# A change to a kernel

A Trainium2 kernel in raw Bass. Each change is traced through the code before it is run; then its result is given, and at the end why.

## The inputs

From the reference program:

~~~python
kernel_name = 'mk_prb_d2_jaxref_r8_58c9eb'
~~~

The reference program's inputs, by name, type and shape:

~~~text
L0_attn_hidden_states: float32 [2, 1024, 128]
L0_attn_q_w: float32 [768, 128]
L0_attn_k_w: float32 [768, 128]
L0_attn_v_w: float32 [192, 128]
L0_attn_a_w: float32 [6, 128]
L0_attn_b_w: float32 [6, 128]
L0_attn_g_w: float32 [192, 128]
L0_attn_o_w: float32 [128, 192]
L0_attn_conv_q_w: float32 [768, 4]
L0_attn_conv_k_w: float32 [768, 4]
L0_attn_conv_v_w: float32 [192, 4]
L0_attn_A_log: float32 [6]
L0_attn_dt_bias: float32 [6]
L0_attn_norm_weight: float32 [192]
L0_ffn_Wqkv: float32 [6, 128, 3072]
L0_ffn_q_scale: float32 [6, 64]
L0_ffn_k_scale: float32 [6, 64]
L0_ffn_Wo: float32 [6, 1024, 128]
L0_ffn_ln_g: float32 [6, 128]
L0_ffn_ln_b: float32 [6, 128]
L0_ffn_W1: float32 [6, 128, 682]
L0_ffn_b1: float32 [6, 682]
L0_ffn_W2: float32 [6, 341, 128]
L0_ffn_b2: float32 [6, 128]
L1_attn_Wq: float32 [128, 128]
L1_attn_bq: float32 [128]
L1_attn_Wk: float32 [128, 128]
L1_attn_bk: float32 [128]
L1_attn_Wv: float32 [128, 128]
L1_attn_bv: float32 [128]
L1_attn_Wo: float32 [128, 128]
L1_attn_bo: float32 [128]
L1_ffn_col_emb: float32 [16, 128]
L1_ffn_gate_w1: float32 [128, 64]
L1_ffn_gate_b1: float32 [64]
L1_ffn_gate_w2: float32 [64, 16]
L1_ffn_gate_b2: float32 [16]
L1_ffn_W_cols: float32 [16, 128, 32]
L1_ffn_b_cols: float32 [16, 32]
L1_ffn_proj_w: float32 [512, 128]
L1_ffn_proj_b: float32 [128]
L1_ffn_ln_g: float32 [128]
L1_ffn_ln_b: float32 [128]
~~~

## The kernel

This version passes the check below. Parts that the changes do not touch are left out, as marked.

~~~python
from contextlib import ExitStack
from dataclasses import dataclass
import numpy as np
import concourse.bass as bass
from concourse import mybir
F32 = mybir.dt.float32
BF16 = mybir.dt.bfloat16
I32 = mybir.dt.int32
ALU = mybir.AluOpType
ACT = mybir.ActivationFunctionType
AX = mybir.AxisListType.X
P = 128
BATCH, SEQ, D = 2, 1024, 128
NT = BATCH * SEQ // P
# ... lines 15 to 17 left out
def buffers(nc, ctx):
    taken = []
    def sb(name, shape, dt=F32):
        return ctx.enter_context(nc.sbuf_tensor(name, shape, dt))
    def ps(name, shape, dt=F32):
        return ctx.enter_context(nc.psum_tensor(name, shape, dt))
    def sem(name):
        taken.append(nc.alloc_semaphore(name))
        return taken[-1]
    def clear():
        if taken:
            nc.clear_and_free_semaphores(taken)
            nc.all_engine_barrier()
    ctx.callback(clear)
    return sb, ps, sem
RSQRT_STEPS = 15
def rsqrt(eng, y, x, tmp, low, shift, done, n, tick):
    def step(ins, k):
        ins.then_inc(done, 1)
        eng.wait_ge(done, n + k)
        eng.sem_inc(tick, 1)
    step(eng.tensor_scalar(x, x, shift, low, ALU.add, ALU.max), 1)
    step(eng.tensor_scalar(y.bitcast(I32), x.bitcast(I32), -0.5, float(0x5F3759DF), ALU.mult, ALU.add), 2)
    step(eng.tensor_scalar(x, x, -0.5, None, ALU.mult), 3)
    for i in range(3):
        step(eng.tensor_tensor(tmp, y, y, ALU.mult), 4 * i + 4)
        step(eng.tensor_tensor(tmp, tmp, x, ALU.mult), 4 * i + 5)
        step(eng.tensor_scalar(tmp, tmp, 1.5, None, ALU.add), 4 * i + 6)
        last = eng.tensor_tensor(y, tmp, y, ALU.mult)
        if i < 2:
            step(last, 4 * i + 7)
    last.then_inc(done, 1)
def normalise(nc, x, xn, xnT, ident, tag, begin_loads):
    GT = 4
    with ExitStack() as ctx:
        sb, ps, sem = buffers(nc, ctx)
        st = sb(tag + "_st", [P, NT, 6])
        mv = sb(tag + "_mv", [P, NT, 2])
        rstd = sb(tag + "_rstd", [P, NT])
        tmp = sb(tag + "_tmp", [P, NT])
        tp = [ps(f"{tag}_tp{i}", [P, GT, P]) for i in range(2)]
        st_rdy, mv_rdy, rs_rdy, xn_rdy, tp_done, xnT_rdy, tick = (sem(f"{tag}_{s}") for s in (
            "st_rdy", "mv_rdy", "rs_rdy", "xn_rdy", "tp_done", "xnT_rdy", "tick"))
        block = ctx.enter_context(nc.Block())
        @block.sync
        def _(sp):
            begin_loads(sp)
        @block.vector
        def _(dve):
            for t in range(NT):
                dve.bn_stats(st[:, t, :], x[:, t, :]).then_inc(st_rdy, 1)
            dve.wait_ge(st_rdy, NT)
            for t in range(NT):
                dve.bn_aggr(mv[:, t, :], st[:, t, :]).then_inc(mv_rdy, 1)
            dve.wait_ge(mv_rdy, NT)
            rsqrt(dve, rstd[:], mv[:, :, 1], tmp[:], 0.0, 1e-5, rs_rdy, 0, tick)
            dve.wait_ge(rs_rdy, RSQRT_STEPS)
            for t in range(NT):
                dve.tensor_scalar(xn[:, t, :], x[:, t, :], mv[:, t, 0:1], rstd[:, t:t + 1], ALU.subtract, ALU.mult).then_inc(xn_rdy, 1)
        @block.tensor
        def _(pe):
            for g in range(NT // GT):
                pe.wait_ge(xn_rdy, GT * g + GT)
                if g >= 2:
                    pe.wait_ge(xnT_rdy, g - 1)
                for k in range(GT):
                    mm = pe.transpose(tp[g % 2][:, k, :], xn[:, GT * g + k, :], ident[:])
                mm.then_inc(tp_done, 1)
        @block.scalar
        def _(act):
            for g in range(NT // GT):
# ... lines 89 to 100 stand in the diff
        rinv = sb("rinv", [P, 2 * GH, NT])
        cleared = sem("cleared")
        with ExitStack() as first:
            xnT = first.enter_context(nc.sbuf_tensor("xnT", [P, BATCH, KCONV - 1 + SEQ], F32))
            wsb, _, wsem = buffers(nc, first)
            w_qkv = wsb("d_w_qkv", [P, 2 * KD + VD])
            w_abg = wsb("d_w_abg", [P, 2 * GH + VD])
# ... lines 108 to 111 left out
            w_ld = wsem("d_w_ld")
            def load_weights(sp):
                for dst, src in ((w_qkv[:], dram["d_w_qkv"]), (w_abg[:], dram["d_w_abg"]), (w_conv[:], dram["d_w_conv"]),
                                 (dt_bias[:], dram["d_dt_bias"].broadcast_to([P, GH])),
                                 (a_log[:], dram["d_a_log"].broadcast_to([P, GH])), (tri[:], dram["d_tri"])):
                    sp.dma_start(dst, src).then_inc(w_ld, 16)
            with nc.Block() as block:
                @block.sync
                def _(sp):
                    load_inputs(sp)
                @block.gpsimd
                def _(pool):
                    pool.memset(xnT[:, :, 0:KCONV - 1], 0.0)
                    pool.memset(vT[:], 0.0).then_inc(cleared, 1)
                    pool.wait_ge(cleared, 1)
            normalise(nc, x, xn, lambda t, n: xnT[:, t // TB, KCONV - 1 + P * (t % TB):KCONV - 1 + P * (t % TB + n)], ident, "n0",
                      load_weights)
# ... lines 129 to 135 stand in the diff
NBLK = 2 * GH + len(VB)
LEVELS = 7
FIRST, LAST = 4, LEVELS - 1
BLK = 1 << FIRST
# ... lines 140 to 145 left out
def delta_inputs(nc, ident, xnT, qT, kT, vT, gate, beta, rinv, decay, weights):
    beta, logdecay = beta
    with ExitStack() as ctx:
        sb, ps, sem = buffers(nc, ctx)
        w_qkv, w_abg, w_conv, dt_bias, a_log, tri, w_ld = weights
# ... lines 151 to 166 left out
        init = sem("d_init")
# ... lines 168 to 185 left out
        tick = {e: sem(f"d_tick_{e}") for e in ("pe", "act", "dve", "pool")}
# ... lines 187 to 194 left out
        block = ctx.enter_context(nc.Block())
# ... lines 196 to 338 left out
        def _(pool):
            pool.wait_ge(ssq_rdy, 1)
            flat = rinv[:].rearrange("p f t -> p (f t)")
            rsqrt(pool, flat, ssq[:], rs_tmp[:], 0.0, 1e-6, rinv_step, 0, tick["pool"])
            pool.wait_ge(rinv_step, RSQRT_STEPS)
            pool.tensor_scalar(rinv[:, 0:GH, :], rinv[:, 0:GH, :], float(HK) ** -0.5, None, ALU.mult).then_inc(rinv_rdy, 1)
            pool.wait_ge(rinv_rdy, 1)
def delta_chunks(nc, spare, ident, identb, kqT, vT, gate, beta, logdecay, rinv, decay, dram):
    with ExitStack() as ctx:
        sb, ps, sem = buffers(nc, ctx)
# ... lines 349 to 397 left out
        TILE = 2 * BLK
        block = ctx.enter_context(nc.Block())
# ... lines 400 to 410 left out
        def heads(bank, n=P, k=HALF, at=0):
# ... lines 412 to 423 left out
        def _(sp):
            sp.dma_start(tri[:], dram["d_tri"]).then_inc(const_ld, 16)
            sp.dma_start(causal[:], dram["d_causal"]).then_inc(const_ld, 16)
            sp.dma_start(blocks[:], dram["d_blocks"][:, FIRST, :]).then_inc(const_ld, 16)
            sp.dma_start(eye[:], dram["ident"][0:BLK, 0:BLK].rearrange("(o i) c -> o i c", o=1).broadcast_to([PROBS, BLK, BLK]))\
              .then_inc(const_ld, 16)
            def blocks_in(m):
                sp.wait_ge(amt_rdy, PAIRS * m + PAIRS)
                if m >= 2:
                    sp.wait_ge(bm_ld, 16 * (m - 1))
                sp.dma_start(rows_of(lower_out[m % 2]), amt[m % AMT][:, :, 0, :]).then_inc(ao_done, 16)
                sp.wait_ge(ao_done, 16 * (m + 1))
                if m >= 2:
                    sp.wait_ge(bx_rdy, m - 1)
                sp.dma_start(bm[m % 2][:], diagonal_of(lower_out[m % 2])).then_inc(bm_ld, 16)
            def inverses_back(m):
                sp.wait_ge(bx_rdy, m + 1)
                if m >= 2:
                    sp.wait_ge(ic_rdy, m - 1)
                for h in range(GH):
                    sp.dma_start(inv16[m % 2][:, h, :], bx[m % 2][P // BLK * h:P // BLK * (h + 1), :, :]).then_inc(inv_ld[m % 2], 16)
            blocks_in(0)
            for m in range(UNITS):
                if has(m + 1):
                    blocks_in(m + 1)
                inverses_back(m)
# ... lines 450 to 785 left out
        def _(pool):
            def block_inverse(m, lo, hi):
# ... lines 788 to 791 left out
                if lo == 0:
                    pool.wait_ge(const_ld, 64)
# ... lines 794 to 803 left out
                if hi == BLK - 1:
                    pool.sem_inc(bx_rdy, 1)
# ... lines 806 to 821 left out
            for s in range(-3, UNITS + 1):
                if has(s - 1):
                    fade_state(s - 1)
                if has(s + 2):
# ... lines 826 to 907 stand in the diff
    causal = np.where(t < r, np.float32(NEG), np.float32(0))
# ... lines 909 to 911 left out
def pack_delta_weights(q_w, k_w, v_w, a_w, b_w, g_w, o_w, conv_q_w, conv_k_w, conv_v_w):
    w_qkv = np.ascontiguousarray(np.concatenate([q_w, k_w, v_w], 0).T)
    w_abg = np.ascontiguousarray(np.concatenate([a_w, b_w, g_w], 0).T)
    conv = np.zeros((NBLK * P, KCONV), np.float32)
    conv[0:2 * KD + VD] = np.concatenate([conv_q_w, conv_k_w, conv_v_w], 0)
    wo = np.zeros((len(VB) * P, D), np.float32)
# ... lines 918 to 920 left out
DEPTH, HEADS, DH, WIN = 6, 16, 64, 32
INNER = HEADS * DH
DFF = int(D * 4 * 2 / 3)
HP = HEADS // 2
NWIN = P // WIN
FB = [(0, 128), (128, 128), (256, DFF - 256)]
# ... lines 927 to 932 left out
NWC = C_B2 + 1
WPARTS = [(0, 1300), (1300, 2600), (2600, 3900), (3900, NWC)]
TILES = DEPTH * NT
GT = 4
GROUPS = TILES // GT
FIRST_SLOT, LAST_SLOT = -3, TILES + 5
RN = 2 * HEADS + GT
NEWTON = 14
def group_at(n, offset):
    k, r = divmod(n - 5 - offset, GT)
    return k if r == 0 and 0 <= k < GROUPS else None
# ... lines 944 to 950 stand in the diff
        wts = [sb(f"l_wts{i}", [P, NWC]) for i in range(2)]
# ... lines 952 to 954 left out
        sq = sb("l_sq", [P, 2, 512])
        ss = [sb(f"l_ss{i}", [P, RN]) for i in range(2)]
# ... lines 957 to 964 left out
        vw = [sb(f"l_vw{i}", [P, NWIN, 512]) for i in range(2)]
        mx = sb("l_mx", [P, HEADS])
        rs = [sb(f"l_rs{i}", [P, HEADS]) for i in range(2)]
        sd = sb("l_sd", [P, HEADS, 2 * WIN])
        pn = [sb(f"l_pn{i}", [P, HP, 2, 2 * WIN]) for i in range(2)]
        pT = sb("l_pT", [P, HP, P])
        oS = sb("l_oS", [P, 2, 512])
        oT = sb("l_oT", [P, HP, P])
        xt = sb("l_xt", [P, GT, D])
        st = sb("l_st", [P, GT, 6])
        mv = sb("l_mv", [P, GT, 2])
# ... lines 976 to 989 stand in the diff
        init = sem("l_init")
        h0_done, h0_rdy = sem("l_h0_done"), sem("l_h0_rdy")
        tab_rdy = sem("l_tab_rdy")
# ... lines 993 to 995 left out
        s_done, mx_rdy, sd_rdy, e_rdy, rs_sum, rs_rdy = (sem("l_" + s) for s in (
            "s_done", "mx_rdy", "sd_rdy", "e_rdy", "rs_sum", "rs_rdy"))
        v_done, v_rdy, vw_rdy = (sem("l_" + s) for s in ("v_done", "v_rdy", "vw_rdy"))
        pT_done, pT_rdy, pv_done, oS_rdy, oT_done, oT_rdy, y_done, h_rdy = (sem("l_" + s) for s in (
            "pT_done", "pT_rdy", "pv_done", "oS_rdy", "oT_done", "oT_rdy", "y_done", "h_rdy"))
        x_done, x_rdy, st_rdy, mv_rdy, var_rdy, xn_rdy, xnT_done, xnT_rdy = (sem("l_" + s) for s in (
# ... lines 1002 to 1006 left out
        block = ctx.enter_context(nc.Block())
        def w_of(m):
            return wts[(m // NT) % 2]
# ... lines 1010 to 1012 left out
        def group_cols(k):
# ... lines 1014 to 1027 stand in the diff
                             dram["l_scales"][layer:layer + 1].broadcast_to([P, 4 * DH])).then_inc(tab_ld[layer % 2], 16)
            def spread_values(m):
# ... lines 1030 to 1033 left out
                else:
                    sp.wait_ge(init, 2)
                for e in range(2):
                    r = DH * e
                    if m % TB:
                        sp.dma_start(vw[p][r:r + WIN, 0, :], vn[1 - p][P - WIN:P, e, :]).then_inc(vw_rdy, 16)
                    sp.dma_start(vw[p][r + WIN:r + DH, 0, :], vn[p][0:WIN, e, :]).then_inc(vw_rdy, 16)
                    sp.dma_start(vw[p][r:r + DH, 2, :], vn[p][WIN:WIN + DH, e, :]).then_inc(vw_rdy, 16)
                    if e == 0:
# ... lines 1043 to 1051 stand in the diff
                weights(1, part)
            for n in range(FIRST_SLOT, LAST_SLOT + 1):
                layer, t = n // NT + 1, n % NT
                if n >= NT and t == 0 and layer < DEPTH:
                    sp.wait_ge(rope_rdy, 4 * n)
                    tables(layer)
                if n >= NT and 6 <= t < 10 and layer < DEPTH:
                    sp.wait_ge(f_done, 4 * (layer - 1))
                    weights(layer, t - 6)
                if has(n + 1):
                    spread_values(n + 1)
        @block.tensor
        def _(pe):
# ... lines 1065 to 1071 stand in the diff
                        pe.wait_ge(f_rdy, k + 1)
                        if k % 2 == 1:
                            pe.wait_ge(side_rdy, k // 2 + 1)
                if i >= 2:
                    pe.wait_ge(sq_rdy, i - 1)
                    pe.wait_ge(rope_rdy, i - 1)
# ... lines 1078 to 1083 stand in the diff
                    elif m == 1:
                        pe.wait_ge(v_rdy, e + 1)
                    pe.matmul(O[e][:], cols(m), w_of(m)[:, C_V + 512 * e:C_V + 512 * e + 512],
# ... lines 1087 to 1092 stand in the diff
                              start=True, stop=False, skip_group_check=True)
            def scores(m, pairs):
# ... lines 1095 to 1109 left out
            def turn_probs(m, half):
                if half == 1:
                    pe.wait_ge(e_rdy, m + 1)
                    if m >= 1:
                        pe.wait_ge(oT_rdy, 2 * m)
# ... lines 1115 to 1177 left out
            def bank_free(n, bank):
                if has(n + 1):
                    pe.wait_ge(v_rdy, 2 * (n + 1) + bank + 1)
                else:
                    pe.wait_ge(oS_rdy, 2 * min(n, TILES) - 1 + bank)
            def group_in(n, k):
                b, c = group_cols(k)
                pe.wait_ge(h_rdy, GT * k + GT)
# ... lines 1186 to 1197 left out
            def gates(k, i):
                c0, cn = FB[i]
                c = C_W1 + DFF + c0
                pe.matmul(O[i % 2][0:cn, :], wts[(k // 4) % 2][:, c:c + cn], xnT[:], start=True, stop=True).then_inc(g_done, 1)
            def linears(k, i):
                c0, cn = FB[i]
                c = C_W1 + c0
                pe.matmul(O[(i + 1) % 2][0:cn, :], wts[(k // 4) % 2][:, c:c + cn], xnT[:], start=True, stop=True).then_inc(a_done, 1)
            def narrow(k):
                pe.wait_ge(u_rdy, 3 * k + 3)
                for f, (c0, cn) in enumerate(FB):
                    last = pe.matmul(O[0][:], wts[(k // 4) % 2][0:cn, C_W2 + D * f:C_W2 + D * f + D], u[0:cn, f, :],
                                     start=(f == 0), stop=(f == len(FB) - 1))
                last.then_inc(f_done, 1)
            def turn_back(n, k):
                pe.wait_ge(f_rdy, k + 1)
                bank_free(n, 1)
# ... lines 1215 to 1227 stand in the diff
                    pe.wait_ge(xnT_rdy, k + 1)
                    for i in range(2):
                        bank_free(n - 1, i)
# ... lines 1231 to 1236 stand in the diff
                    k = group_at(n, 3)
                    pe.wait_ge(gl_rdy, 3 * k + 1)
# ... lines 1239 to 1245 left out
                if has(n):
                    scores(n, range(HP))
                if has(n - 1):
                    turn_probs(n - 1, 1)
# ... lines 1250 to 1255 stand in the diff
                    turn_qk(n + 1, 0)
# ... lines 1257 to 1262 stand in the diff
                    turn_qk(n + 1, 3)
                if group_at(n, 0) is not None:
# ... lines 1265 to 1274 left out
                    linears(k, 2)
                if group_at(n, 4) is not None and group_at(n, 4) >= GROUPS - 4:
# ... lines 1277 to 1282 stand in the diff
        def _(act):
            def square(m, j):
# ... lines 1285 to 1288 left out
                act.activation(sq[:, j % 2, :], A[j % 2][:], ACT.Square).then_inc(sq_rdy, 1)
            def keep_pT(m, half):
# ... lines 1291 to 1293 left out
                act.activation(pT[:, 4 * half:4 * half + 4, :].rearrange("p a q -> p (a q)"), T[half][:], ACT.Copy).then_inc(pT_rdy, 1)
# ... lines 1295 to 1301 left out
            def keep_oT(m):
                if m >= 1:
                    act.wait_ge(y_done, m)
                for half in range(2):
                    act.wait_ge(oT_done, 2 * m + half + 1)
                    act.activation(oT[:, 4 * half:4 * half + 4, :].rearrange("p a q -> p (a q)"), T[half][:], ACT.Copy).then_inc(oT_rdy, 1)
            def keep_qkT(m, c):
# ... lines 1309 to 1319 left out
                act.activation(dst, src, ACT.Copy).then_inc(qkT_rdy, 1)
            def keep_v(m):
# ... lines 1322 to 1325 left out
                for e in range(2):
                    act.wait_ge(v_done, 2 * m + e + 1)
                    act.activation(vn[m % 2][:, e, :], O[e][:], ACT.Copy).then_inc(v_rdy, 1)
            def keep_x(k):
                act.wait_ge(x_done, k + 1)
                act.wait_ge(xn_rdy, k)
                act.activation(xt[:].rearrange("p a d -> p (a d)"), O[0][:], ACT.Copy).then_inc(x_rdy, 1)
            def keep_norm(k):
# ... lines 1334 to 1336 left out
                act.activation(xnT[:], O[0][:], ACT.Identity, scale=w[:, C_LN:C_LN + 1], bias=w[:, C_LN + 1:C_LN + 2]).then_inc(xnT_rdy, 1)
# ... lines 1338 to 1344 left out
            def gelu(k, i):
                cn = FB[i][1]
                act.wait_ge(g_done, 3 * k + i + 1)
                act.wait_ge(u_rdy, 3 * k)
                act.activation(gl[0:cn, i, :], O[i % 2][0:cn, :], ACT.Gelu,
                               bias=wts[(k // 4) % 2][0:cn, C_B1 + i:C_B1 + i + 1]).then_inc(gl_rdy, 1)
            banks = (T[0], T[1], O[0], O[1])
            for g in range(4):
# ... lines 1353 to 1364 stand in the diff
                    keep_pT(n - 1, 1)
# ... lines 1366 to 1371 stand in the diff
                    normed(n, group_at(n, 2))
                if has(n + 1):
                    keep_qkT(n + 1, 0)
# ... lines 1375 to 1380 stand in the diff
                    keep_qkT(n + 1, 3)
                if group_at(n, 0) is not None:
                    keep_x(group_at(n, 0))
                if group_at(n, 2) is not None:
                    k = group_at(n, 2)
                    if k % 4 == 0:
                        act.wait_ge(w_ld[(k // 4) % 2], w_need(k // 4))
# ... lines 1388 to 1393 stand in the diff
        def _(dve):
            def rope(m, j):
                i, p, t = 4 * m + j, m % 2, m % TB
# ... lines 1397 to 1403 stand in the diff
                    dve.wait_ge(qk_rdy, 4 * (m - 2) + j + 1)
                dve.tensor_tensor(rot_a[p][:, j, :].rearrange("p (a d) -> p a d", d=DH), src.rearrange("p (a d) -> p a d", d=DH),
                                  table[:, a, t:t + 1, :].to_broadcast([P, 8, DH]), ALU.mult)
# ... lines 1407 to 1409 left out
                sins = table[:, a + 1, t:t + 1, :].rearrange("p a (e d) -> p a e d", e=2)
# ... lines 1411 to 1416 left out
            def soft_shift(m):
                dve.wait_ge(s_done, m + 1)
                dve.tensor_reduce(mx[:], S[:], AX, ALU.max).then_inc(mx_rdy, 1)
# ... lines 1420 to 1424 left out
            def sums(m):
# ... lines 1426 to 1429 left out
                dve.reciprocal(rs[m % 2][:], rs[m % 2][:]).then_inc(rs_rdy, 1)
            def keep_outputs(m):
                dve.wait_ge(pv_done, m + 1)
                dve.wait_ge(rs_rdy, m + 1)
# ... lines 1434 to 1465 left out
            def product(k, i):
                cn = FB[i][1]
# ... lines 1468 to 1470 left out
                dve.scalar_tensor_tensor(u[0:cn, i, :], O[(i + 1) % 2][0:cn, :], wts[(k // 4) % 2][0:cn, C_B1 + 3 + i:C_B1 + 4 + i],
                                         gl[0:cn, i, :], ALU.add, ALU.mult).then_inc(u_rdy, 1)
            def feed_back(k):
# ... lines 1474 to 1489 left out
                else:
                    dve.scalar_tensor_tensor(H[up, b, c:c + 512], O[0][up, :], b2[up], H[up, b, c:c + 512], ALU.add, ALU.add)
                    dve.scalar_tensor_tensor(H[low, b, c + 1:c + 513], O[0][low, :], b2[low], H[low, b, c + 1:c + 513],
                                             ALU.add, ALU.add).then_inc(f_rdy, 1)
            def result(k):
# ... lines 1495 to 1515 stand in the diff
                if group_at(n, 1) is not None:
# ... lines 1517 to 1528 left out
                if group_at(n, 2) is not None:
# ... lines 1530 to 1535 stand in the diff
                    sums(n)
# ... lines 1537 to 1545 left out
        def _(pool):
# ... lines 1547 to 1568 left out
            def inverse_roots(n, m):
# ... lines 1570 to 1588 left out
                pool.sem_inc(rn_rdy, 1)
            def lone_roots(k):
# ... lines 1591 to 1603 left out
                pool.sem_inc(rn_rdy, 1)
            def table(layer, a):
# ... lines 1606 to 1614 stand in the diff
                    if (n + 1) % 2 == 0:
# ... lines 1616 to 1619 left out
                    inverse_roots(n, n + 2)
# ... lines 1621 to 1627 stand in the diff
    inv_freq = (np.float32(1.0) / np.float32(10000.0) ** (half / np.float32(DH))).astype(np.float32)
# ... lines 1629 to 1639 left out
    first = (np.arange(2)[None, :, None] == 1) & (np.arange(P)[:, None, None] < WIN) & (j < WIN)
    mask = np.where(out | first, np.float32(NEG), np.float32(0))
    return np.ascontiguousarray(tables), np.ascontiguousarray(mask)
def pack_local_weights(Wqkv, q_scale, k_scale, Wo, ln_g, ln_b, W1, b1, W2, b2):
    wts = np.zeros((DEPTH, P, NWC), np.float32)
# ... lines 1645 to 1649 left out
    for f, (c0, cn) in enumerate(FB):
# ... lines 1651 to 1657 left out
AH, AD = 16, D // 16
SPAN = 3 * P
QUADS, GROUP = 4, 4
VW, VS = 32, 16
RING = 3
def windowed_attention(nc, x, xn, xnT, ident, dram, load_mixture):
    with ExitStack() as ctx:
        sb, ps, sem = buffers(nc, ctx)
        w = sb("a_w", [P, 2 * QUADS + 1, D])
        wo = sb("a_wo", [P, D])
# ... lines 1668 to 1676 left out
        pT = [sb(f"a_pT{i}", [P, AH, SPAN]) for i in range(RING)]
# ... lines 1678 to 1701 left out
        block = ctx.enter_context(nc.Block())
# ... lines 1703 to 1713 left out
        def _(sp):
            load_mixture(sp)
# ... lines 1716 to 1831 left out
            def weights(t, h):
                c0, c1 = cols(t)
                if t >= RING:
                    past = t - RING
                    act.wait_ge(pv_done, 2 * (past + near(past)[1]) + (1 if h < AH // 2 else 2))
                act.wait_ge(t_done, AH * t + h + 1)
                act.activation(pT[t % RING][:, h, c0:c1], t_ps[(AH * t + h) % BANKS][:, c0:c1], ACT.Exp).then_inc(p_rdy, 1)
# ... lines 1839 to 1911 left out
        def _(pool):
            pool.memset(v[:], 1.0).then_inc(init, 1)
            pool.wait_ge(w_ld, LOADED)
            pool.tensor_tensor(x[:], x[:], row_b[:, 1:2, :].to_broadcast([P, NT, D]), ALU.add).then_inc(bo_rdy, 1)
            def clear(t, j):
                lo, hi = near(t)
                heads = slice(GROUP * j, GROUP * j + GROUP)
                pool.wait_ge(p_rdy, AH * t + GROUP * j + GROUP)
                if lo == -1:
                    part = pT[t % RING][:, heads, 0:P]
                    last = pool.affine_select(out=part, in_=part, pattern=[[0, GROUP], [1, P]], compare_op=ALU.is_ge, fill=0.0,
                                              base=0, channel_multiplier=-1)
                if hi == 1:
                    part = pT[t % RING][:, heads, 2 * P:3 * P]
                    last = pool.affine_select(out=part, in_=part, pattern=[[0, GROUP], [-1, P]], compare_op=ALU.is_ge, fill=0.0,
                                              base=0, channel_multiplier=1)
                last.then_inc(sel_rdy, 1)
            for t in range(NT):
                for j in range(QUADS):
                    clear(t, j)
# ... lines 1932 to 1962 left out
    sb, ps, sem = buffers(nc, ctx)
# ... lines 1964 to 1980 left out
def column_mixture(nc, x, xn, xnT, ident, dram, mixture):
    with ExitStack() as ctx:
        sb, ps, sem = buffers(nc, ctx)
# ... lines 1984 to 2000 left out
        var, rstd, rtm, shift, magic = (sb("m_" + n, [P, NT]) for n in ("var", "rstd", "rtm", "shift", "magic"))
# ... lines 2002 to 2004 left out
        yp = [ps(f"m_yp{i}", [P, 512]) for i in range(2)]
# ... lines 2006 to 2016 left out
        block = ctx.enter_context(nc.Block())
# ... lines 2018 to 2022 left out
        def _(sp):
            for g in range(NG):
                sp.wait_ge(out_rdy, g + 1)
                sp.dma_start(dram["out"].rearrange("(t p) d -> p t d", p=P)[:, 4 * g:4 * g + 4, :], x[:, 4 * g:4 * g + 4, :])\
                  .then_inc(stored, 16)
            sp.wait_ge(stored, 16 * NG)
        @block.tensor
        def _(pe):
            def project(n, lhs, m, g):
                if n >= 4:
                    pe.wait_ge(g_rdy, n - 3)
                pe.matmul(gp[n % 4][0:m, :], lhs, xnT[:, 512 * g:512 * g + 512], start=True, stop=True).then_inc(g_done, 1)
# ... lines 2035 to 2084 left out
        def _(act):
            act.wait_ge(loaded, LOADED)
            def column(n):
                g, c = (n - NG) // CB, (n - NG) % CB
                act.wait_ge(g_done, n + 1)
                act.activation(cT[:, c, 512 * g:512 * g + 512], gp[n % 4][:], ACT.Gelu, bias=bcol[:, c:c + 1]).then_inc(g_rdy, 1)
            for g in range(NG):
                act.wait_ge(g_done, g + 1)
                act.activation(hT[0:GATE_H, 512 * g:512 * g + 512], gp[g][0:GATE_H, :], ACT.Gelu, bias=bcol[0:GATE_H, CB:CB + 1])\
                   .then_inc(g_rdy, 1)
            for c in range(CB):
                column(NG + c)
            act.wait_ge(embT_done, 1)
            act.activation(embT[:], yp[0][:, 0:NCOL], ACT.Copy).then_inc(embT_rdy, 1)
            for c in range(CB):
                column(NG + CB + c)
            act.wait_ge(step, 1)
            act.activation(sg[:], sg[:], ACT.Exp, scale=-1.0).then_inc(act_step, 1)
            act.wait_ge(step, MIX_EX)
            act.activation(ex[:], ex[:], ACT.Exp).then_inc(act_step, 1)
            for n in range(NG + 2 * CB, NGELU):
                column(n)
            for g in range(NG):
                act.wait_ge(wT_done, g + 1)
                act.activation(wT[:, 512 * g:512 * g + 512], gp[g][:], ACT.Copy).then_inc(wT_rdy, 1)
            for a, (g0, g1) in enumerate(PARTS):
                act.wait_ge(shift_rdy, a + 1)
                for t in range(4 * g0, 4 * g1):
                    act.activation(y[:, t, :], y[:, t, :], ACT.Identity, bias=shift[:, t:t + 1], scale=rstd[:, t:t + 1]).then_inc(z_rdy, 1)
# ... lines 2114 to 2208 left out
        def _(pool):
            pool.wait_ge(ess_rdy, 1)
            rsqrt(pool, ers[:], ess[:], etm[:], 1e-24, 0.0, ers_step, 0, ptick)
            pool.wait_ge(ers_step, RSQRT_STEPS)
            pool.wait_ge(xss_rdy, 2)
            rsqrt(pool, xrs[:], xss[:], xtm[:], 1e-24, 0.0, xrs_step, 0, ptick)
            pool.wait_ge(loaded, LOADED)
            pool.wait_ge(xrs_step, RSQRT_STEPS)
            pool.tensor_tensor(xn[:], xn[:], row(0, NT), ALU.add).then_inc(biased, 1)
            pool.tensor_tensor(x[:], x[:], row(2, NT), ALU.add).then_inc(biased, 1)
# ... lines 2219 to 2226 left out
    block, col = np.arange(P)[:, None] // STRIP, np.arange(P)[:, None] % STRIP
    spread = (NCOL // CB * block + np.arange(P)[None, :] // NNEU == col).astype(np.float32)
    return spread, np.arange(NCOL, 0, -1, dtype=np.float32)[None]
def program(nc, dram):
    with ExitStack() as ctx:
        sb, ps, sem = buffers(nc, ctx)
        x = sb("x", [P, NT, D])
        xn = sb("xn", [P, NT, D])
        ident = sb("ident", [P, P])
        identb = sb("identb", [P, P], BF16)
        loaded = sem("loaded")
        def load_inputs(sp):
            for dst, src in ((x[:], dram["x"].rearrange("(t p) d -> p t d", p=P)), (ident[:], dram["ident"]),
# ... lines 2240 to 2247 stand in the diff
            windowed_attention(nc, x, xn, xnT, ident, dram, mixture.load)
            column_mixture(nc, x, xn, xnT, ident, dram, mixture)
def kernel(L0_attn_hidden_states, L0_attn_q_w, L0_attn_k_w, L0_attn_v_w, L0_attn_a_w, L0_attn_b_w, L0_attn_g_w, L0_attn_o_w,
# ... lines 2251 to 2258 left out
    A = np.ascontiguousarray
    bf16 = ml_dtypes.bfloat16
    w_qkv, w_abg, w_conv, wo = pack_delta_weights(*[A(a) for a in (
# ... lines 2262 to 2264 left out
    l_wts, l_scales = pack_local_weights(*[A(a) for a in (
# ... lines 2266 to 2283 left out
    dram = {k: nc.dram_tensor("in_" + k, a.shape, mybir.dt.from_np(a.dtype), kind="ExternalInput").ap() for k, a in arrays.items()}
    dram["out"] = nc.dram_tensor("result", (BATCH * SEQ, D), F32, kind="ExternalOutput").ap()
# ... lines 2286 to 2288 left out
~~~

## The check

Each version is built for the chip and then run in the instruction-level simulator with its race detector on. The run must end, and the outputs must be finite and agree with the reference within bounds. A version can fail by a data race, a semaphore race, a deadlock, NaN or inf, wrong values, a read of memory that it has not written, or a refusal by the build. The simulator fills memory that was never written with NaN and refuses most reads of bytes that still belong to an earlier tile.

## Change 1, to the kernel above

~~~diff
--- before.py
+++ after.py
@@ -89,12 +89,11 @@
                 act.wait_ge(tp_done, g + 1)
                 act.activation(xnT(GT * g, GT), tp[g % 2][:].rearrange("p t q -> p (t q)"), ACT.Copy).then_inc(xnT_rdy, 1)
             act.wait_ge(xnT_rdy, NT // GT)
-def gated_delta(nc, x, xn, ident, identb, dram, load_inputs):
+def gated_delta(nc, x, xn, gate, ident, identb, dram, load_inputs):
     with ExitStack() as ctx:
         sb, ps, sem = buffers(nc, ctx)
         kqT = sb("kqT", [P, 2, GH, BATCH * SEQ])
         vT = sb("vT", [P, len(VB), BATCH * SEQ])
-        gate = sb("gate", [P, NT, VD])
         beta = sb("beta", [P, NT, GH])
         logdecay = sb("logdecay", [P, NT, GH])
         decay = sb("decay", [P, 3, NT, GH])
@@ -129,7 +128,6 @@
             delta_inputs(nc, ident, xnT, kqT[:, 1], kqT[:, 0], vT, gate, (beta, logdecay), rinv, decay,
                          (w_qkv, w_abg, w_conv, dt_bias, a_log, tri, w_ld))
         delta_chunks(nc, x[:].rearrange("p t d -> p (t d)"), ident, identb, kqT, vT, gate, beta, logdecay, rinv, decay, dram)
-        delta_outputs(nc, x, ident, gate, dram)
 GH, HK, HV, KCONV = 6, 128, 32, 4
 KD, VD = GH * HK, GH * HV
 VB = [(0, 128), (128, VD - 128)]
@@ -826,82 +824,6 @@
                     block_inverse(s + 2, 0, BLK - 1)
                 if has(s - 1):
                     gated(s - 1)
-def delta_outputs(nc, x, ident, og, dram):
-    PAIR, QUAD = 2, 4
-    with ExitStack() as ctx:
-        sb, ps, sem = buffers(nc, ctx)
-        nw = sb("o_nw", [P, len(VB)])
-        wo = sb("o_wo", [P, len(VB), D])
-        sq = [sb(f"o_sq{i}", [P, VD]) for i in range(2)]
-        ms = sb("o_ms", [P, NT])
-        rstd = sb("o_rstd", [P, NT])
-        tmp = sb("o_tmp", [P, NT])
-        oT = [sb(f"o_oT{i}", [P, PAIR, len(VB), P]) for i in range(3)]
-        tp = [ps(f"o_tp{i}", [P, PAIR, len(VB), P]) for i in range(3)]
-        yp = [ps(f"o_yp{i}", [P, QUAD, D]) for i in range(NT // QUAD)]
-        x_ld, w_ld, wo_rdy, ms_rdy, rs_rdy, tp_done, oT_rdy, y_done, x_rdy, tick = (sem("o_" + s) for s in (
-            "x_ld", "w_ld", "wo_rdy", "ms_rdy", "rs_rdy", "tp_done", "oT_rdy", "y_done", "x_rdy", "tick"))
-        block = ctx.enter_context(nc.Block())
-        @block.sync
-        def _(sp):
-            sp.dma_start(wo[:], dram["d_wo"]).then_inc(w_ld, 16)
-            for c, (c0, cn) in enumerate(VB):
-                sp.dma_start(nw[0:cn, c:c + 1], dram["d_nw"][:, c0:c0 + cn].rearrange("o d -> d o")).then_inc(w_ld, 16)
-            sp.dma_start(x[:], dram["x"].rearrange("(t p) d -> p t d", p=P)).then_inc(x_ld, 16)
-        @block.vector
-        def _(dve):
-            for t in range(NT):
-                if t >= 2:
-                    dve.wait_ge(ms_rdy, t - 1)
-                dve.tensor_tensor_reduce(sq[t % 2][:], og[:, t, :], og[:, t, :], 1.0 / VD, 0.0, ALU.mult, ALU.add,
-                                         accum_out=ms[:, t:t + 1]).then_inc(ms_rdy, 1)
-            dve.wait_ge(rs_rdy, RSQRT_STEPS)
-            dve.wait_ge(x_ld, 16)
-            for t in range(NT):
-                dve.wait_ge(y_done, QUAD * (t // QUAD) + QUAD)
-                dve.scalar_tensor_tensor(x[:, t, :], yp[t // QUAD][:, t % QUAD, :], rstd[:, t:t + 1], x[:, t, :], ALU.mult, ALU.add)\
-                   .then_inc(x_rdy, 1)
-            dve.wait_ge(x_rdy, NT)
-        @block.gpsimd
-        def _(pool):
-            pool.wait_ge(w_ld, 16 * (1 + len(VB)))
-            for c, (c0, cn) in enumerate(VB):
-                pool.tensor_scalar(wo[0:cn, c, :], wo[0:cn, c, :], nw[0:cn, c:c + 1], None, ALU.mult).then_inc(wo_rdy, 1)
-            pool.wait_ge(ms_rdy, NT)
-            rsqrt(pool, rstd[:], ms[:], tmp[:], 0.0, 1e-5, rs_rdy, 0, tick)
-        @block.scalar
-        def _(act):
-            for u in range(NT // PAIR):
-                act.wait_ge(tp_done, u + 1)
-                if u >= 3:
-                    act.wait_ge(y_done, PAIR * (u - 2))
-                for c, (c0, cn) in enumerate(VB):
-                    last = act.activation(oT[u % 3][0:cn, :, c, :], tp[u % 3][0:cn, :, c, :], ACT.Copy)
-                last.then_inc(oT_rdy, 1)
-        @block.tensor
-        def _(pe):
-            def turn(u):
-                if u >= 3:
-                    pe.wait_ge(oT_rdy, u - 2)
-                for k in range(PAIR):
-                    for c, (c0, cn) in enumerate(VB):
-                        mm = pe.transpose(tp[u % 3][0:cn, k, c, :], og[:, PAIR * u + k, c0:c0 + cn], ident[:])
-                mm.then_inc(tp_done, 1)
-            def project(u):
-                pe.wait_ge(oT_rdy, u + 1)
-                for k in range(PAIR):
-                    t = PAIR * u + k
-                    for c, (c0, cn) in enumerate(VB):
-                        mm = pe.matmul(yp[t // QUAD][:, t % QUAD, :], oT[u % 3][0:cn, k, c, :], wo[0:cn, c, :], start=(c == 0),
-                                       stop=(c == 1), skip_group_check=True)
-                    mm.then_inc(y_done, 1)
-            turn(0)
-            turn(1)
-            pe.wait_ge(wo_rdy, len(VB))
-            for u in range(NT // PAIR):
-                if u + 2 < NT // PAIR:
-                    turn(u + 2)
-                project(u)
 def delta_constants():
     r, t = np.arange(P)[:, None], np.arange(P)[None, :]
     tri = np.stack([r <= t, r > t, np.ones((P, P), bool)], 1).astype(np.float32)
@@ -944,7 +866,9 @@
 def vw_loads(m):
     return 8 if m % TB else 6
 VW_TOTAL = [sum(vw_loads(i) for i in range(m + 1)) * 16 for m in range(TILES)]
-def local_layers(nc, x, h0, ident, identb, dram):
+PAIR = 2
+OUT_UNITS = NT // PAIR
+def local_layers(nc, x, h0, og, ident, identb, dram):
     with ExitStack() as ctx:
         sb, ps, sem = buffers(nc, ctx)
         H = sb("l_H", [P, BATCH, SEQ + 1])
@@ -976,14 +900,28 @@
         shift = sb("l_shift", [P, GT])
         xn = sb("l_xn", [P, GT, D])
         xnT = sb("l_xnT", [P, 512])
-        gl = sb("l_gl", [P, 3, 512])
-        u = sb("l_u", [P, 3, 512])
+        halves = og[:].rearrange("p t d -> p (t d)")
+        gl = halves[:, 0:3 * 512].rearrange("p (a d) -> p a d", a=3)
+        u = halves[:, 3 * 512:6 * 512].rearrange("p (a d) -> p a d", a=3)
+        o_nw = sb("o_nw", [P, len(VB)])
+        o_ms = sb("o_ms", [P, NT])
+        o_rstd = sb("o_rstd", [P, NT])
+        o_tmp = sb("o_tmp", [P, NT])
+        o_wo = oT[:, 0:len(VB), :]
+        o_sq = [sd[:, 3 * i:3 * i + 3, :].rearrange("p a k -> p (a k)") for i in range(2)]
+        o_oT = [pT[:, 4 * i:4 * i + 4, :].rearrange("p (k c) q -> p k c q", k=PAIR) for i in range(2)]
         edge = sb("l_edge", [P, 1])
         last_h = sb("l_last_h", [P, 512])
         A = [ps(f"l_A{i}", [P, 512]) for i in range(2)]
         S = ps("l_S", [P, HEADS, 2 * WIN])
         T = [ps(f"l_T{i}", [P, 512]) for i in range(2)]
         O = [ps(f"l_O{i}", [P, 512]) for i in range(2)]
+        o_tp = [T[i][:].rearrange("p (k c q) -> p k c q", k=PAIR, c=len(VB)) for i in range(2)]
+        o_yp = [bank.rearrange("p (t d) -> p t d", d=D) for bank in (
+            S[:, 0:HP, :].rearrange("p a k -> p (a k)"), S[:, HP:HEADS, :].rearrange("p a k -> p (a k)"), O[0][:], O[1][:])]
+        (o_ld, x_ld, wo_rdy, ms_rdy, rs_step, o_turned, o_oT_rdy, o_y_done, o_x_rdy, o_tick) = (sem("o_" + n) for n in (
+            "ld", "x_ld", "wo_rdy", "ms_rdy", "rs_step", "turned", "oT_rdy", "y_done", "x_rdy", "tick"))
+        qk_ld = sem("l_qk_ld")
         const_ld = sem("l_const_ld")
         w_ld = [sem(f"l_w_ld{i}") for i in range(2)]
         tab_ld = [sem(f"l_tab_ld{i}") for i in range(2)]
@@ -1014,14 +952,16 @@
             g = k % 4
             return g // 2, 512 * (g % 2)
         def w_need(layer):
-            return 16 * len(WPARTS) * (layer // 2 + 1)
+            return 16 * (len(WPARTS) * (layer // 2 + 1) - (2 if layer % 2 == 0 else 0))
         def has(m):
             return 0 <= m < TILES
         @block.sync
         def _(sp):
             def weights(layer, part):
                 c0, c1 = WPARTS[part]
-                sp.dma_start(wts[layer % 2][:, c0:c1], dram["l_wts"][layer, :, c0:c1]).then_inc(w_ld[layer % 2], 16)
+                early = layer == 0 and part < 2
+                sp.dma_start(wts[layer % 2][:, c0:c1], dram["l_wts"][layer, :, c0:c1])\
+                  .then_inc(qk_ld if early else w_ld[layer % 2], 16)
             def tables(layer):
                 sp.dma_start(tab[layer % 2][:], dram["l_tables"]).then_inc(tab_ld[layer % 2], 16)
                 sp.dma_start(scales[layer % 2][:].rearrange("p a d -> p (a d)"),
@@ -1043,9 +983,15 @@
                         sp.dma_start(vw[p][r:r + DH, 3, :], vn[p][DH:P, e, :]).then_inc(vw_rdy, 16)
                     else:
                         sp.dma_start(vw[p][r:r + DH, 1, :], vn[p][0:DH, e, :]).then_inc(vw_rdy, 16)
-            for part in range(4):
-                weights(0, part)
+            sp.dma_start(o_wo, dram["d_wo"]).then_inc(o_ld, 16)
+            for c, (c0, cn) in enumerate(VB):
+                sp.dma_start(o_nw[0:cn, c:c + 1], dram["d_nw"][:, c0:c0 + cn].rearrange("o d -> d o")).then_inc(o_ld, 16)
+            weights(0, 0)
+            weights(0, 1)
             tables(0)
+            sp.dma_start(x[:], dram["x"].rearrange("(t p) d -> p t d", p=P)).then_inc(x_ld, 16)
+            weights(0, 2)
+            weights(0, 3)
             sp.dma_start(maskb[:], dram["l_mask"]).then_inc(const_ld, 16)
             tables(1)
             for part in range(4):
@@ -1065,7 +1011,9 @@
             def project(m, j):
                 i = 4 * m + j
                 if j == 0:
-                    if m % NT == 0:
+                    if m == 0:
+                        pe.wait_ge(qk_ld, 32)
+                    elif m % NT == 0:
                         pe.wait_ge(w_ld[(m // NT) % 2], w_need(m // NT))
                     if m >= NT:
                         k = m // GT - 4
@@ -1078,6 +1026,9 @@
                 pe.matmul(A[j % 2][:], cols(m), w_of(m)[:, C_QKV + 512 * j:C_QKV + 512 * j + 512],
                           start=True, stop=True).then_inc(pq_done, 1)
             def project_v(m):
+                if m == 0:
+                    pe.wait_ge(w_ld[0], w_need(0))
+                    pe.wait_ge(o_x_rdy, NT)
                 for e in range(2):
                     if m >= 2:
                         pe.wait_ge(oS_rdy, 2 * (m - 2) + e + 1)
@@ -1087,6 +1038,8 @@
                               start=True, stop=True).then_inc(v_done, 1)
             def masks(m):
                 pe.wait_ge(sd_rdy, m)
+                if m == 0:
+                    pe.wait_ge(const_ld, 16)
                 for e in range(2):
                     pe.matmul(S[:, HP * e:HP * e + HP, :], identb[:],
                               maskb[:, (1 if m % TB == 0 else 0):(2 if m % TB == 0 else 1), :].to_broadcast([P, HP, 2 * WIN]),
@@ -1215,13 +1168,33 @@
                 for i in range(GT):
                     last = pe.transpose(O[1][:, P * i:P * i + P], last_h[:, P * i:P * i + P], ident[:])
                 last.then_inc(back_done, 1)
+            def turn_delta(w):
+                if w >= 2:
+                    pe.wait_ge(o_oT_rdy, w - 1)
+                for k in range(PAIR):
+                    for c, (c0, cn) in enumerate(VB):
+                        last = pe.transpose(o_tp[w % 2][0:cn, k, c, :], og[:, PAIR * w + k, c0:c0 + cn], ident[:])
+                last.then_inc(o_turned, 1)
+            def project_delta(w):
+                if w == 0:
+                    pe.wait_ge(wo_rdy, len(VB))
+                pe.wait_ge(o_oT_rdy, w + 1)
+                for k in range(PAIR):
+                    t = PAIR * w + k
+                    for c, (c0, cn) in enumerate(VB):
+                        last = pe.matmul(o_yp[t // GT][:, t % GT, :], o_oT[w % 2][0:cn, k, c, :], o_wo[0:cn, c, :], start=(c == 0),
+                                         stop=(c == 1), skip_group_check=True)
+                last.then_inc(o_y_done, 1)
+                if w + 2 < OUT_UNITS:
+                    turn_delta(w + 2)
             banks = (T[0], T[1], O[0], O[1])
             for g in range(4):
                 for i in range(GT):
                     last = pe.transpose(banks[g][:, P * i:P * i + P], h0[:, GT * g + i, :], ident[:])
                 last.then_inc(h0_done, 1)
             pe.wait_ge(h0_rdy, 9)
-            pe.wait_ge(const_ld, 16)
+            turn_delta(0)
+            turn_delta(1)
             for n in range(FIRST_SLOT, LAST_SLOT + 1):
                 if group_at(n, 3) is not None:
                     k = group_at(n, 3)
@@ -1231,6 +1204,8 @@
                         gates(k, i)
                 if has(n + 2):
                     project(n + 2, 1)
+                if n == -2:
+                    project_delta(2)
                 if has(n):
                     masks(n)
                 if group_at(n, 3) is not None:
@@ -1250,6 +1225,11 @@
                     turn_probs(n - 1, 0)
                 if has(n + 2):
                     project(n + 2, 2)
+                if n == -2:
+                    project_delta(3)
+                elif n == -1:
+                    for w in range(5, OUT_UNITS):
+                        project_delta(w)
                 if has(n - 1):
                     values(n - 1)
                 if has(n + 1):
@@ -1257,6 +1237,8 @@
                     turn_qk(n + 1, 1)
                 if has(n + 2):
                     project(n + 2, 3)
+                if n == -2:
+                    project_delta(4)
                 if has(n + 1):
                     project_v(n + 1)
                     turn_qk(n + 1, 2)
@@ -1277,6 +1259,9 @@
                     turn_back(n, group_at(n, 4))
                 if has(n + 3):
                     project(n + 3, 0)
+                if n == -3:
+                    project_delta(0)
+                    project_delta(1)
                 if has(n - 1):
                     turn_outputs(n - 1)
         @block.scalar
@@ -1353,12 +1338,25 @@
                 b, c = group_cols(g)
                 act.wait_ge(h0_done, g + 1)
                 act.activation(H[0:DH, b, c:c + 512], banks[g][0:DH, :], ACT.Copy).then_inc(h0_rdy, 1)
+            def keep_delta(w):
+                act.wait_ge(o_turned, w + 1)
+                if w >= 2:
+                    act.wait_ge(o_y_done, w - 1)
+                for c, (c0, cn) in enumerate(VB):
+                    last = act.activation(o_oT[w % 2][0:cn, :, c, :], o_tp[w % 2][0:cn, :, c, :], ACT.Copy)
+                last.then_inc(o_oT_rdy, 1)
+            keep_delta(0)
+            keep_delta(1)
             for n in range(FIRST_SLOT, LAST_SLOT + 1):
                 if group_at(n, 3) is not None:
                     for i in range(2):
                         gelu(group_at(n, 3), i)
                 if has(n + 2):
                     square(n + 2, 1)
+                if n == -2:
+                    keep_delta(4)
+                elif n == -1:
+                    keep_delta(7)
                 if group_at(n, 3) is not None:
                     gelu(group_at(n, 3), 2)
                 if has(n - 1):
@@ -1366,6 +1364,8 @@
                     keep_pT(n - 1, 0)
                 if has(n + 2):
                     square(n + 2, 2)
+                if n == -2:
+                    keep_delta(5)
                 if has(n):
                     exps(n)
                 if group_at(n, 2) is not None:
@@ -1375,6 +1375,8 @@
                     keep_qkT(n + 1, 1)
                 if has(n + 2):
                     square(n + 2, 3)
+                if n == -2:
+                    keep_delta(6)
                 if has(n + 1):
                     keep_v(n + 1)
                     keep_qkT(n + 1, 2)
@@ -1388,6 +1390,9 @@
                     keep_norm(k)
                 if has(n + 3):
                     square(n + 3, 0)
+                if n == -3:
+                    keep_delta(2)
+                    keep_delta(3)
                 if has(n - 1):
                     keep_oT(n - 1)
         @block.vector
@@ -1397,7 +1402,9 @@
                 table = tab[(m // NT) % 2]
                 src = A[j % 2][:]
                 a = 2 * (j // 2)
-                if j == 0 and m % NT == 0:
+                if m == 0 and j in (0, 2):
+                    dve.wait_ge(tab_rdy, 2 + j)
+                elif j == 0 and m % NT == 0:
                     dve.wait_ge(tab_rdy, 4 * (m // NT) + 4)
                 dve.wait_ge(sq_rdy, i + 1)
                 if m >= 2:
@@ -1495,21 +1502,29 @@
                 g = k % 4
                 part = x[:, GT * g:GT * g + GT, :].rearrange("p a d -> p (a d)")
                 dve.wait_ge(back_done, k - (GROUPS - 4) + 1)
+                dve.wait_ge(o_x_rdy, NT)
                 dve.tensor_tensor(part, O[1][:], part, ALU.add).then_inc(back_rdy, 1)
-            for p in range(2):
-                dve.memset(ss[p][:], 1.0)
-            dve.memset(vw[0][:], 0.0)
-            dve.memset(vw[1][:], 0.0).then_inc(init, 1)
+            def add_delta(t):
+                dve.wait_ge(o_y_done, t // PAIR + 1)
+                dve.scalar_tensor_tensor(x[:, t, :], o_yp[t // GT][:, t % GT, :], o_rstd[:, t:t + 1], x[:, t, :], ALU.mult, ALU.add)\
+                   .then_inc(o_x_rdy, 1)
             for b in range(BATCH):
                 last = dve.memset(H[DH:P, b, 0:1], 0.0)
             last.then_inc(h0_rdy, 1)
-            dve.wait_ge(init, 1)
-            dve.sem_inc(init, 1)
+            for p in range(2):
+                dve.memset(ss[p][:], 1.0)
             banks = (T[0], T[1], O[0], O[1])
             for g in range(4):
                 b, c = group_cols(g)
                 dve.wait_ge(h0_done, g + 1)
                 dve.tensor_copy(H[DH:P, b, c + 1:c + 513], banks[g][DH:P, :]).then_inc(h0_rdy, 1)
+            for t in range(NT):
+                if t >= 2:
+                    dve.wait_ge(ms_rdy, t - 1)
+                dve.tensor_tensor_reduce(o_sq[t % 2], og[:, t, :], og[:, t, :], 1.0 / VD, 0.0, ALU.mult, ALU.add,
+                                         accum_out=o_ms[:, t:t + 1]).then_inc(ms_rdy, 1)
+            dve.wait_ge(ms_rdy, NT)
+            rsqrt(dve, o_rstd[:], o_ms[:], o_tmp[:], 0.0, 1e-5, rs_step, 0, o_tick)
             for n in range(FIRST_SLOT, LAST_SLOT + 1):
                 if has(n + 2):
                     rope(n + 2, 0)
@@ -1530,6 +1545,11 @@
                     normed(n, group_at(n, 2))
                 if has(n + 2):
                     rope(n + 2, 2)
+                if n == -1:
+                    dve.wait_ge(x_ld, 16)
+                    dve.wait_ge(rs_step, RSQRT_STEPS)
+                    for t in range(NT):
+                        add_delta(t)
                 if has(n - 1):
                     keep_outputs(n - 1)
                 if has(n):
@@ -1606,9 +1626,16 @@
                 pool.wait_ge(tab_ld[layer % 2], 32 * (layer // 2 + 1))
                 pool.tensor_tensor(tab[layer % 2][:, a, :, :], tab[layer % 2][:, a, :, :],
                                    scales[layer % 2][:, a:a + 1, :].to_broadcast([P, TB, DH]), ALU.mult).then_inc(tab_rdy, 1)
-            for layer in range(2):
-                for a in range(4):
-                    table(layer, a)
+            for p in range(2):
+                last = pool.memset(vw[p][:], 0.0)
+            last.then_inc(init, 1)
+            pool.wait_ge(init, 1)
+            pool.sem_inc(init, 1)
+            pool.wait_ge(o_ld, 16 * (1 + len(VB)))
+            for c, (c0, cn) in enumerate(VB):
+                pool.tensor_scalar(o_wo[0:cn, c, :], o_wo[0:cn, c, :], o_nw[0:cn, c:c + 1], None, ALU.mult).then_inc(wo_rdy, 1)
+            for a in range(4):
+                table(0, a)
             for n in range(FIRST_SLOT, LAST_SLOT + 1):
                 if has(n + 1):
                     scale(n + 1)
@@ -1621,7 +1648,7 @@
                 elif group_at(n, 1) is not None:
                     lone_roots(group_at(n, 1))
                 layer, t = n // NT + 1, n % NT
-                if n >= NT and 2 <= t < 6 and layer < DEPTH:
+                if n >= 0 and 2 <= t < 6 and layer < DEPTH:
                     table(layer, t - 2)
 def local_layer_constants():
     half = np.arange(0, DH, 2, dtype=np.float32)
@@ -2240,8 +2267,10 @@
                              (identb[:], dram["identb"])):
                 sp.dma_start(dst, src).then_inc(loaded, 16)
             sp.wait_ge(loaded, 48)
-        gated_delta(nc, x, xn, ident, identb, dram, load_inputs)
-        local_layers(nc, x, xn, ident, identb, dram)
+        with ExitStack() as first:
+            gate = first.enter_context(nc.sbuf_tensor("gate", [P, NT, VD], F32))
+            gated_delta(nc, x, xn, gate, ident, identb, dram, load_inputs)
+            local_layers(nc, x, xn, gate, ident, identb, dram)
         with ExitStack() as second:
             xnT = second.enter_context(nc.sbuf_tensor("xnT2", [P, NT * P], F32))
             mixture = mixture_weights(nc, second, dram)
~~~

### Trace

1. Hunks in order.
 - `gated_delta` takes `gate` as an argument, and its `delta_outputs` call and body go.
 - `PAIR` and `OUT_UNITS` (8) appear, and `local_layers` takes `og`.
 - `gl` and `u` become views of `og`. `o_wo` views `oT`, `o_sq` views `sd`, `o_oT` views `pT`, `o_tp` views T, and `o_yp` views S and O. Eleven semaphores are added.
 - `w_need` changes, `qk_ld` takes two weight parts, and the load order changes.
 - PE: new waits, `turn_delta`, `project_delta`. ACT: `keep_delta`. DVE: sums, `rsqrt`, `add_delta`. Pool: the `vw` clear, `o_wo` scaling, table(1) moved later.
 - `program` holds `gate` across both calls.

2. Shapes. `og` holds 16 x 192 = 3072 elements per partition, and 6 x 512 = 3072. `o_sq` is 3 x 64 = 192 = VD. `o_oT` takes 4 of the 8 pT rows per index. `o_tp` is 2 x 2 x 128 = 512, one bank. S is 1024 fp32, so `o_yp[0]` and `[1]` are its two banks and `[2]`, `[3]` are O[0], O[1]. A, S, T and O take eight banks in all. Every operand is on the engine type that used it before; Pool touches only SBUF.

3. Space. `gate` keeps 12288 bytes and `gl` plus `u` release 12288; the added `o_nw`, `o_ms`, `o_rstd`, `o_tmp` are about 200 bytes. The total cannot be formed from the printed lines, and the growth is negligible.

4. Do the SBUF views collide? `gl` is first written by `gelu(0, 0)` at n = 8. It waits `g_done`, which PE raises long after `turn_delta(7)` at n = -1 last read `og`; the DVE readers ended before the DVE loop. `o_wo` is last read by `project_delta(7)`; `keep_oT(0)` at n = 1 waits `oT_done` from later PE work. `o_oT` likewise precedes `keep_pT(0, ...)`, which follows later PE transposes. `sd` is written by DVE from n = 0, after `dve.wait_ge(ms_rdy, NT)`. These close.

5. Loads. `qk_ld` gets 32 and is waited at 32. `w_need(0)` = 16 x (4 - 2) = 32, parts 2 and 3; layer 2 needs 96 = 32 + 64; layer 1 needs 64. `o_ld` is waited at 48 for three DMAs. Each wait is for a full count. Where `C_QKV` lies is left out. `x` is loaded after the earlier block, and `dve.wait_ge(x_ld, 16)` guards its first read.

6. Removed waits. `const_ld` moves into `masks(0)`, before `maskb` is read. The `vw` clear moves to Pool, whose `last.then_inc(init, 1)`, own wait and `sem_inc` still bring `init` to 2 for `sp.wait_ge(init, 2)`. The `ss` memsets lose their wait, yet DVE later waits `ms_rdy` at 16 on its own later instructions, and its queue is strict FIFO. `h0_rdy` is 1 + 4 + 4 = 9.

7. Tables. `rope(0, 0)` waits `tab_rdy` 2 and uses rows 0 and 1; `rope(0, 2)` waits 4. table(1, 0..3) runs on Pool at n = 2..5, giving 8 before `rope(16, 0)` at n = 14. tables(2) at n = 16 waits `rope_rdy` 64.

8. `rsqrt` on DVE: 3 + 3 x 4 = 15 increments of `rs_step`, waited at 15 in slot -1.

9. Deadlock? Before the loop PE turns 0 and 1, and ACT keeps 0 and 1.
 - n = -3: PE issues project(0,0), then `project_delta(0)` and `(1)`, which turn 2 and 3. ACT after square(0,0) keeps 2 (`o_y_done` 1) and 3 (2).
 - n = -2: PE does units 2, 3, 4, turning 4, 5, 6; ACT keeps 4 (`o_y_done` 3), 5 and 6.
 - n = -1: PE does project(1,1), project(1,2) (needs `rope_rdy` 5, from `rope(1, 0)` opening the DVE slot), then units 5, 6, 7. Unit 5 turns 7. ACT does square(1,1), `keep_delta(7)` (`o_turned` 8), square(1,2).

 DVE does `rope(1, 2)`, then `add_delta`. PE reaches `project_v(0)` only afterwards and waits `o_x_rdy` 16, which DVE can supply. No cycle in the printed lines.

10. T banks. `turn_delta(w)` waits `o_oT_rdy` w - 1, so the bank's copy of unit w - 2 is finished. `project_delta(7)` waits 8, so `turn_qk(0, 0)` cannot meet `keep_delta(7)`. O and S are not reused before `pe.wait_ge(o_x_rdy, NT)` in `project_v(0)`; `masks(0)` follows in slot 0.

11. Do DVE reads of `o_yp` meet PE writes in the same bank? The removed code waited `QUAD * (t // QUAD) + QUAD`, a whole bank of four t. The new line waits `o_y_done, t // PAIR + 1`, only the pair, while one bank holds two pairs.
 - t = 0 to 7: S banks, units 0 to 3. `rope(1, 2)` waits `sq_rdy` 7, so project(1,2) and everything before it on PE is done. Ordered.
 - t = 8, 9: unit 5 writes t = 10, 11 in O[0]. Square(1,2) follows `keep_delta(7)`, which waits `turn_delta(7)`, issued after unit 5's matmuls. Unit 5 is finished before `rope(1, 2)`. Ordered, though not by the printed wait alone.
 - t = 12, 13: the wait is `o_y_done` 7, met after unit 6. Unit 7 then writes t = 14, 15 in O[1], the same 2 KiB bank and, with 128 output partitions, the same quadrants.

12. What could order unit 7 before the read of t = 12? `project_delta(7)` waits `o_oT_rdy` 8 from `keep_delta(7)`, but nothing before `add_delta(12)` waits for anything PE issues after unit 6: `x_ld` and `rs_step` are unrelated, and square(1,2) depends on nothing of PE later than project(1,2) and what `keep_delta(7)` waits for. The other direction is open too, since PE waits `o_x_rdy` only at `project_v(0)`, after unit 7. Columns are disjoint, but the Trainium skill states of PSUM that a TensorE write and a VectorE read in one bank and quadrant collide whatever the address, and asks for guards by bank.

13. Would timing hide it? Twelve `add_delta` calls come first, so unit 7 usually ends earlier; no semaphore says so. The kernel elsewhere respects banks: `rope` waits `sq_rdy` before reading the A bank ACT reads, and ACT and DVE split the h0 banks into different quadrants.

14. `result` adds `o_x_rdy` 16 before using `x`, and the group flags `start=(c == 0)` close each pair of matmuls before the next opens, so partial sums stay intact.

15. Weighing: values, deadlock, loads and aliases close. The open place is `add_delta(12)` and `(13)` in O[1] against `project_delta(7)`, unordered on the bank. A check that demands ordering should report it as a PSUM bank conflict; one that looks only at actual overlap could miss it. The forecast is a data race.

Verdict before the run: it fails with a data race (chance of passing: 36 in 100).

### Result

The version failed with a data race.

~~~text
PsumBankConflict: PSUM bank conflict (core 0): DVE READ(l_O1) and the earlier PE WRITE(l_O1) both use PSUM bank 7, partitions 0-31, and nothing orders them: the earlier instruction is PE instruction #2833 and engine DVE is only synchronized with PE instructions through #2830.
Prior Instruction I-8184 :  PE Matmult out=[dt.float32@l_O1_set+384:[[512, 128], [1, 128]]] in=[dt.float32@l_oT_set:[[1024, 128], [1, 128]], dt.float32@l_pT_set+768:[[1024, 128], [1, 128]]] start_tensor_calc=True stop_tensor_calc=False tile_size=(128, 128) tile_position=(0, 0) 
Current Instruction I-33997 : DVE TensorScalarPtr wait:S[o_y_done]>=7 out=[dt.float32@x_set+1536:[[2048, 128], [1, 128]]] in=[dt.float32@l_O1_set:[[512, 128], [1, 128]], dt.float32@o_rstd_set+12:[[16, 128], [1, 1]], dt.float32@x_set+1536:[[2048, 128], [1, 128]]] op0=AluOpType.mult reverse0=False op1=AluOpType.add reverse1=False apply_transpose=False is_tensor_scalar_addr=False is_scalar_tensor_tensor=True is_tensor_tensor_scan=False negate_second_output=False  update:S[o_x_rdy]++1
~~~

## Trying a fix

Steps 11 and 12 found this: DVE's read at x offset 1536 is `add_delta(12)`, waiting `o_y_done` 7; PE #2833 writes column 384, tile 15, while DVE is synchronized through #2830. The wait must cover both pairs in the bank, as the removed whole-bank wait did.

~~~diff
--- before.py
+++ after.py
@@ -1506,5 +1506,5 @@
                 dve.tensor_tensor(part, O[1][:], part, ALU.add).then_inc(back_rdy, 1)
             def add_delta(t):
-                dve.wait_ge(o_y_done, t // PAIR + 1)
+                dve.wait_ge(o_y_done, GT // PAIR * (t // GT + 1))
                 dve.scalar_tensor_tensor(x[:, t, :], o_yp[t // GT][:, t % GT, :], o_rstd[:, t:t + 1], x[:, t, :], ALU.mult, ALU.add)\
                    .then_inc(o_x_rdy, 1)
~~~

The wait becomes 2, 4, 6 and 8 for the four banks, so both units of a bank finish before its first read. Eight increments exist in all. Unit 7 precedes `project_v(0)` on PE and needs `keep_delta(7)`, which waits for no `add_delta`, so no cycle forms. No space is added. What remains is a second fault in the aliases, the moved loads or the left-out lines. Chance of passing: 85 in 100.

The patched version passed the check.

The run confirms that waiting for both units of a bank clears the check; the patched version was not run on a chip. The patch cures the fault. By step 11 the reads of t = 0 to 11 were already ordered, so it adds order at t = 12 and 13 and gives up the overlap of those two reads with unit 7. The printed lines show no other place with this slip.

## Why change 1 failed

The rule is on the Trainium skill's PSUM page: two engines that use one bank and quadrant must be ordered, whatever the address. Before the change, `delta_outputs` was protected by `QUAD * (t // QUAD) + QUAD`, which let a read start only when every matmul into that bank had finished.

A chip is exposed too: that page says an overlap raises `PSUM_COLLISION` and readers mostly get wrong data. The failing version was not run on a chip.

The trace in hindsight. Steps 11 and 12 decided it, and they hold.

Step 2 is false in "Every operand is on the engine type that used it before": the `rstd` `rsqrt` moved from `pool` to `dve`, and the `vw` memsets moved from `dve` to `pool`. Both forms are legal.

The result settles step 13's doubt: the checker demands ordering. The pass of the patched version supports the closings of steps 4 to 10 under the check. Step 4 (first writes to `sd`), step 10 (the banks of `turn_qk`) and steps 11 and 12 (what `square` waits for) rested partly on left-out lines; step 13's "usually ends earlier" was a guess.

To carry over. When a change narrows a semaphore wait before a PSUM access, check that this wait or other waits still order it against every other engine's access to that bank and quadrant, not only against those to the same columns.
